# Splitting the hop epilogue into separate P and V items in the order that ScalarE and VectorE follow

A Trainium2 kernel in raw Bass, reviewed for correctness before it was run.

## The reference

~~~python
import numpy as np
import jax
import jax.numpy as jnp
def _softmax(x, axis=-1):
    return jax.nn.softmax(x, axis=axis)
def _gelu(x):
    return jax.nn.gelu(x, approximate=True)
def _silu(x):
    return jax.nn.silu(x)
def _sigmoid(x):
    return jax.nn.sigmoid(x)
def _layernorm(x, axis=-1, eps=1e-05):
    m = jnp.mean(x, axis=axis, keepdims=True)
    v = jnp.var(x, axis=axis, keepdims=True)
    return (x - m) / jnp.sqrt(v + eps)
def _scatter_add(tgt, idx, src, axis=0):
    return tgt.at[idx].add(src)
def _segment_sum(src, seg, n):
    return jax.ops.segment_sum(src, seg, n)
kernel_name = 'mk_gnn_resnorm_d1_gnn_r32_c59dbb'
def setup_inputs(seed: int=0):
    np.random.seed(seed)
    _w = jnp.asarray
    def _rec_inputs():
        import jax
        import jax.numpy as jnp
        _gk = jax.random.key(seed)
        x = -0.0003713 + 1 * jax.random.normal(jax.random.fold_in(_gk, 1), (3125, 256), jnp.float32)
        src = jax.random.randint(jax.random.fold_in(_gk, 2), (50000,), 0, 3125, jnp.int32)
        dst = jax.random.randint(jax.random.fold_in(_gk, 3), (50000,), 0, 3125, jnp.int32)
        _o = jnp.argsort(dst, stable=True)
        src = src[_o]
        dst = dst[_o]
        edge_type_8 = jax.random.randint(jax.random.fold_in(_gk, 12), (50000,), 0, 8, jnp.int32)
        return (x, src, dst, edge_type_8)
    x, src, dst, edge_type_8 = _rec_inputs()
    def _L0_gnn_setup():
        import jax, jax.numpy as jnp
        import numpy as np
        N, E = (50000, 25000)
        IN = HID = OUT = 256
        K = 3
        def _gcn_norm(edge_index, num_nodes):
            row, col = (edge_index[0], edge_index[1])
            deg = jax.ops.segment_sum(jnp.ones((edge_index.shape[1],), jnp.float32), col, num_segments=num_nodes)
            dis = jnp.where(deg > 0, jax.lax.rsqrt(jnp.maximum(deg, 1.0)), 0.0)
            return dis[row] * dis[col]
        def _tagconv(x, src, dst, norm, W, b):
            out = x @ W[0]
            h = x
            for k in range(1, K + 1):
                msg = norm[:, None] * h[src]
                h = jax.ops.segment_sum(msg, dst, num_segments=x.shape[0])
                out = out + h @ W[k]
            return out + b
        key = jax.random.key(seed)
        ks = jax.random.split(key, 9)
        s = 0.02
        return {'x': jax.random.normal(ks[0], (N, IN), dtype=jnp.float32), 'edge_index': jax.random.randint(ks[1], (2, E), 0, N, dtype=jnp.int32), 'edge_type': jax.random.randint(ks[2], (E,), 0, 8, dtype=jnp.int32), 'W1': jax.random.normal(ks[3], (K + 1, IN, HID), dtype=jnp.float32) * s, 'b1': jnp.zeros((HID,), dtype=jnp.float32), 'W2': jax.random.normal(ks[4], (K + 1, HID, HID), dtype=jnp.float32) * s, 'b2': jnp.zeros((HID,), dtype=jnp.float32), 'W3': jax.random.normal(ks[5], (K + 1, HID, OUT), dtype=jnp.float32) * s, 'b3': jnp.zeros((OUT,), dtype=jnp.float32)}
    _L0_gnn_all = _L0_gnn_setup()
    _L0_gnn_in = {k: v for k, v in _L0_gnn_all.items() if k in ('W1', 'b1', 'W2', 'b2', 'W3', 'b3')}
    del _L0_gnn_all
    return {'x': x, 'src': src, 'dst': dst, 'edge_type_8': edge_type_8, 'L0_gnn_W1': _L0_gnn_in['W1'], 'L0_gnn_b1': _L0_gnn_in['b1'], 'L0_gnn_W2': _L0_gnn_in['W2'], 'L0_gnn_b2': _L0_gnn_in['b2'], 'L0_gnn_W3': _L0_gnn_in['W3'], 'L0_gnn_b3': _L0_gnn_in['b3']}
def reference(x, src, dst, edge_type_8, L0_gnn_W1, L0_gnn_b1, L0_gnn_W2, L0_gnn_b2, L0_gnn_W3, L0_gnn_b3):
    import jax
    import jax.numpy as jnp
    def _L0_gnn_ref(x, edge_index, edge_type, W1, b1, W2, b2, W3, b3):
        import jax, jax.numpy as jnp
        import numpy as np
        N, E = (50000, 25000)
        IN = HID = OUT = 256
        K = 3
        def _gcn_norm(edge_index, num_nodes):
            row, col = (edge_index[0], edge_index[1])
            deg = jax.ops.segment_sum(jnp.ones((edge_index.shape[1],), jnp.float32), col, num_segments=num_nodes)
            dis = jnp.where(deg > 0, jax.lax.rsqrt(jnp.maximum(deg, 1.0)), 0.0)
            return dis[row] * dis[col]
        def _tagconv(x, src, dst, norm, W, b):
            out = x @ W[0]
            h = x
            for k in range(1, K + 1):
                msg = norm[:, None] * h[src]
                h = jax.ops.segment_sum(msg, dst, num_segments=x.shape[0])
                out = out + h @ W[k]
            return out + b
        src, dst = (edge_index[0], edge_index[1])
        norm = _gcn_norm(edge_index, x.shape[0])
        h = jax.nn.relu(_tagconv(x, src, dst, norm, W1, b1))
        h = jax.nn.relu(_tagconv(h, src, dst, norm, W2, b2))
        return _tagconv(h, src, dst, norm, W3, b3)
    edge_index = jnp.stack([src, dst])
    x = _layernorm(x + _L0_gnn_ref(x, edge_index, edge_type_8, L0_gnn_W1, L0_gnn_b1, L0_gnn_W2, L0_gnn_b2, L0_gnn_W3, L0_gnn_b3), axis=-1)
    return x
_drawn_inputs = setup_inputs
def setup_inputs(seed=0):
    import zlib
    import numpy as np
    out = dict(_drawn_inputs(seed))
    spreads = {'L0_gnn_b1': (0.0, 0.544), 'L0_gnn_b2': (0.0, 0.1), 'L0_gnn_b3': (0.0, 0.1)}
    factors = {'L0_gnn_W1': 3.608}
    for name, (base, spread) in spreads.items():
        noise = np.random.default_rng([zlib.crc32(name.encode()), seed]).standard_normal(out[name].shape)
        drawn = base * np.exp(spread * noise) if base else spread * noise
        out[name] = jnp.asarray(drawn.astype(out[name].dtype))
    for name, factor in factors.items():
        out[name] = (out[name] * factor).astype(out[name].dtype)
    return out
~~~

## The kernel before

This version passed the check below.

Parts that the change does not touch are left out, as marked.

~~~python
from contextlib import ExitStack
import concourse.bass as bass
from concourse import mybir
P = 128
N = 3125
E = 50000
F = 256
NT = 25
NP = NT * P
TAIL = N - (NT - 1) * P
GW = 11
NG = 285
BG = 95
NQ = 3
KEYS = NT * GW
WIN = 256
GRAN = 16
NR = 12
BV = 8
NO = 3
NB = 3
FAR = 10000.0
RB = 4
SC = 2048.0
SV = 16.0
EPS = 1e-5
XL = 2 * NT + 16
NCH = -(-E // P)
PT = 9
LOW = 2.0 ** -10
HIGH = 60000.0
AMAX = 87.5
NAM = 4 * NT
ALU = mybir.AluOpType
ACT = mybir.ActivationFunctionType
AX = mybir.AxisListType
# ... lines 37 to 64 left out
def general_path(nc, x, edges, Ws, bb, vd, out, A8, bank, cst, dg, w, g, lnb, identf, onesf, S, s_msg):
# ... lines 66 to 103 left out
    DG = bank[7]
# ... lines 105 to 117 left out
    op("dve", lambda e: e.tensor_scalar(dg[:, 1, :], dg[:, 0, :], 1.0, None, ALU.max))
    op("act", lambda e: e.activation(dg[:, 2, :], dg[:, 1, :], ACT.Sqrt))
    op("dve", lambda e: e.reciprocal(dg[:, 3, :], dg[:, 1, :]))
    op("dve", lambda e: e.tensor_scalar(dg[:, 4, :], dg[:, 0, :], 1.0, None, ALU.min))
    op("dve", lambda e: e.tensor_tensor(cst[:, 0, :], dg[:, 3, :], dg[:, 4, :], ALU.mult))
    op("dve", lambda e: e.reciprocal(dg[:, 5, :], dg[:, 2, :]))
    op("dve", lambda e: e.tensor_tensor(dg[:, 6, :], dg[:, 5, :], dg[:, 1, :], ALU.mult))
    op("dve", lambda e: e.tensor_tensor(dg[:, 7, :], dg[:, 6, :], dg[:, 2, :], ALU.add))
    op("dve", lambda e: e.tensor_scalar(cst[:, 2, :], dg[:, 7, :], 0.5, None, ALU.mult))
    op("dve", lambda e: e.reciprocal(cst[:, 3, :], cst[:, 2, :]))
    wt, wu = w[:, 0, :], w[:, 1, :]
    gt, xt = g[:, 0, :], g[:, 1, :]
# ... lines 130 to 135 left out
    def project(L, k, t, acc, first):
        for c in range(2):
            op("pe", lambda e, c=c: e.matmul(acc, gTs[:, c, t * P:(t + 1) * P], Wf[:, c, k, :],
                                             start=(first and c == 0), stop=False, skip_group_check=True))
    def v_out(t, acc, b):
        op("dve", lambda e: e.tensor_scalar(wt, acc, cst[:, 0, t:t + 1], None, ALU.mult))
        op("sp", lambda e: e.dma_start(vd[b][t * P:(t + 1) * P, :], wt), 16)
    op("dve", lambda e: e.memset(xt, 0.0))
    for t in range(NT):
        op("sp", lambda e, t=t: e.dma_start(xt[0:rows(t), :], x[t * P:t * P + rows(t), :]), 16)
        op("dve", lambda e, t=t: e.tensor_scalar(gt, xt, cst[:, 2, t:t + 1], None, ALU.mult))
        turned(t)
    for L in range(3):
# ... lines 149 to 155 left out
        for k in (2, 1, 0):
            for q in range(NQ):
# ... lines 158 to 163 left out
                def hop_dve(e, i, n0, q=q):
                    e.wait_ge(S["s_ld"], i + n0 + 1)
                    e.tensor_copy(smi[:, 0:1], srcI[:, bass.ds(i, 1)])
                    e.tensor_scalar(sm[:, 0:1], dstF[:, bass.ds(i, 1)], float(-q * PT * P), None,
                                    ALU.add).then_inc(S["s_lp"], 1)
                    e.wait_ge(S["s_lp"], 2 * i + n0 + n0 - NCH + 1)
                    e.tensor_scalar(oh, iot, sm[:, 0:1], None, ALU.is_equal).then_inc(S["s_lp"], 1)
                def hop_pool(e, i, n0, ms=s_msg[loops[0] - 1], src=vd[(k + 1) % 2 if k < 2 else 1]):
                    e.wait_ge(S["s_lp"], 2 * i + n0 + n0 - NCH + 1)
                    e.sem_inc(S["s_pl"], 1)
# ... lines 174 to 183 left out
                for t in tiles:
                    acc = accs[t]
                    if k > 0:
                        v_out(t, acc, k % 2)
                        continue
                    if L < 2:
                        op("dve", lambda e, L=L, t=t: e.tensor_scalar(wt, bb[:, L, :], cst[:, 2, t:t + 1], None,
                                                                      ALU.mult))
                        op("dve", lambda e, acc=acc: e.tensor_tensor(wu, acc, wt, ALU.add))
                        op("dve", lambda e: e.tensor_scalar(gt, wu, 0.0, None, ALU.max))
                        turned(t)
                        continue
                    op("sp", lambda e, t=t: e.dma_start(xt[0:rows(t), :], x[t * P:t * P + rows(t), :]), 16)
                    op("dve", lambda e, t=t, acc=acc: e.scalar_tensor_tensor(wt, acc, cst[:, 3, t:t + 1],
                                                                             bb[:, 2, :], ALU.mult, ALU.add))
                    op("dve", lambda e: e.tensor_tensor(wu, wt, xt, ALU.add))
                    ln = lnb[:, 0, :]
                    op("dve", lambda e: e.bn_stats(ln[:, 0:6], wu))
                    op("dve", lambda e: e.bn_aggr(ln[:, 6:8], ln[:, 0:6]))
                    op("dve", lambda e: e.tensor_scalar(ln[:, 7:8], ln[:, 7:8], EPS, None, ALU.add))
                    op("act", lambda e: e.activation(ln[:, 8:9], ln[:, 7:8], ACT.Sqrt))
                    op("dve", lambda e: e.reciprocal(ln[:, 9:10], ln[:, 8:9]))
                    op("dve", lambda e: e.scalar_tensor_tensor(ln[:, 10:11], ln[:, 9:10], ln[:, 7:8], ln[:, 8:9],
                                                               ALU.mult, ALU.add))
                    op("dve", lambda e: e.reciprocal(ln[:, 11:12], ln[:, 10:11]))
                    op("dve", lambda e: e.tensor_scalar(ln[:, 9:10], ln[:, 11:12], 2.0, None, ALU.mult))
                    op("dve", lambda e: e.tensor_scalar(gt, wu, ln[:, 6:7], ln[:, 9:10], ALU.subtract, ALU.mult))
                    op("sp", lambda e, t=t: e.dma_start(out[t * P:t * P + rows(t), :], gt[0:rows(t), :]), 16)
    def run(eng, name):
        turn = 0
        for n, (who, fn, inc) in enumerate(line):
            if n == 0:
                if name == who:
                    fn(eng)
                turn = 1
                continue
            if who == "loop":
                if name in fn:
                    eng.wait_ge(S["s_turn"], turn)
                    with eng.Fori(0, NCH) as i:
                        fn[name](eng, i, inc * NCH)
                    if name == "pe":
                        eng.wait_ge(S["s_ld"], (inc + 1) * NCH + 1)
                        eng.sem_inc(S["s_turn"], 1)
                turn += 1
                continue
            if who == name:
                eng.wait_ge(S["s_turn"], turn)
                fn(eng).then_inc(S["s_turn"], inc)
            turn += inc
        eng.wait_ge(S["s_turn"], turn)
    return run
def groups_of(t):
    last = [-1] + [min(NG - 1, (P * (i + 1) - 1) // GW) for i in range(NT)]
    return list(range(last[t] + 1, last[t + 1] + 1)) if t < NT else []
def trailing(sched):
    out = []
    for it in sched:
        if it[0] == "P" and it[1:3] == (0, 2):
            t = it[3]
            gs = [("B", gi) for gi in groups_of(t + 1)]
            out += gs[:3] + ([("P", 0, 2, t - 1)] if t else []) + gs[3:]
            if t == NT - 1:
                out.append(it)
        else:
            out.append(it)
    return out
def bass_tag_gnn_layernorm(nc, x, table, heads, edges, Ws, bs, vd, degd, out):
    TRAIL = trailing(schedule())
    SCHED = schedule()
    pe_no, v_no, t_no = {}, {}, {}
    for it in SCHED:
        if it[0] == "T":
            t_no[it[1:]] = len(t_no)
        else:
            pe_no[it[1:]] = len(pe_no)
            if it[2] > 0:
                v_no[it[1:]] = len(v_no)
    vbuf = {(L, k): (L + 3 - k) % 2 for L in range(3) for k in (3, 2, 1)}
    with ExitStack() as ctx:
        def sb(name, shape, dt):
            return ctx.enter_context(nc.sbuf_tensor(name, shape, dt))
        def ps(name, shape, dt):
            return ctx.enter_context(nc.psum_tensor(name, shape, dt))
        def sem(name):
            return ctx.enter_context(nc.semaphore(name))
        A8 = sb("A8", [P, NT, NP], F8)
        V = [sb(f"V{i}", [P, NT, 512], F16) for i in range(2)]
        gT = sb("gT", [P, NT, 2, 2, P], F16)
        Whl = sb("Whl", [P, 3, 2, 4, 512], F16)
        bb = sb("bb", [P, 3, F], F32)
        identf = sb("identf", [P, P], F32)
        KBk = sb("KBk", [P, 2 * NG], F32)
        KBb = sb("KBb", [P, 2 * NG + BV], F16)
        dgw = sb("dgw", [BG, NQ, GW], F32)
        dgT = sb("dgT", [NT, P], F32)
        iotaK = sb("iotaK", [P, KEYS + 1], F16)
        thr = sb("thr", [P, 2, NQ], F32)
        cnt = sb("cnt", [P, 4], F32)
        idx = sb("idx", [P, 4], I32)
        dg = sb("dg", [P, 8, NT], F32)
        cst = sb("cst", [P, 5, NT], F32)
        xr = sb("xr", [P, RB, F], F32)
        t1 = sb("t1", [P, RB, F], F32)
        t2 = sb("t2", [P, 2, F], F32)
        w = sb("w", [P, RB, F], F32)
# ... lines 290 to 292 left out
        stat = sb("stat", [P, 12 * NT + 3], F32)
        ast = sb("ast", [P, NAM], F32)
        chk = sb("chk", [P, 40], F32)
        want = sb("want", [1, 4], F32)
# ... lines 297 to 300 left out
        Wsc = v1[:, 4096:8192].bitcast(F32).rearrange("p (m n) -> p m n", m=8)
        w12 = Whl[:, 1:3, :, :, :].rearrange("p l c k n -> p (l c k n)")
        OB = w12[:, 0:NO * P * BV].rearrange("p (r j v) -> p r j v", r=NO, v=BV)
        OK = w12[:, 3072:3072 + NR * 276].rearrange("p (r e) -> p r e", r=NR)
        iotaB = w12[:, 7168:7168 + P * BV].rearrange("p (j v) -> p j v", v=BV)
        g1 = gT[:, :, :, :, :].rearrange("p a b c d -> p (a b c d)")
        H = g1[:, 0:6250].bitcast(I32)
        junk = g1[:, 6256:6256 + N]
        G = g1[:, 9472:9472 + 3072].bitcast(I32).rearrange("p (q s e) -> p q s e", q=NQ, s=2)
        tmi = w[:, 0:2, :]
        tmf = t1
        bank = [ps(f"pb{i}", [P, 512], F32) for i in range(8)]
        PB = bank[0:NB]
        TB = bank[3:5]
        BB = bank[5:7]
        names = ("s_h s_w s_b s_cst s_cnt s_idx s_gat s_wk s_ki s_kt s_kb s_oh s_vis s_ev s_ob s_dw s_dr s_dz s_dt s_wq s_wi s_deg s_dg s_sq s_cs "
                 "s_whi s_wp s_x s_ps s_a1 s_d1 s_a2 s_v s_gx s_g s_tp s_th s_tl s_z s_ln s_sd s_o s_dd s_st s_ck s_pk s_flag s_turn s_lp s_ld s_pl").split()
        S = {n: sem(n) for n in names}
        s_xl = [sem(f"s_xl{i}") for i in range(RB)]
        s_ol = [sem(f"s_ol{i}") for i in range(RB)]
        s_msg = [sem(f"s_msg{i}") for i in range(9 * NQ)]
        s_gl = [sem(f"s_gl{i}") for i in range(NQ)]
        block = ctx.enter_context(nc.Block())
        general = general_path(nc, x, edges, Ws, bb, vd, out, A8, bank, cst, dg, w, g, lnb, identf, onesf, S, s_msg)
        def ending(eng, name):
            eng.wait_ge(S["s_flag"], 1)
# ... lines 327 to 330 left out
        def _(sp):
# ... lines 332 to 338 left out
            for i in range(RB):
                sp.dma_start(xr[:, i, :], x[i * P:(i + 1) * P, :]).then_inc(s_xl[i], 16)
            for L in range(3):
                sp.dma_start(bb[:, L, :], bs[L].rearrange("(a n) -> a n", a=1).broadcast_to([P, F])).then_inc(S["s_b"], 16)
            sp.wait_ge(S["s_dw"], NQ)
            sp.dma_start(degd[0:NG * GW].rearrange("(q p w) -> p q w", q=NQ, w=GW), dgw[:, :, :])\
              .then_inc(S["s_dr"], 16)
            sp.wait_ge(S["s_dr"], 16)
# ... lines 347 to 350 left out
            for i in range(RB, XL):
                if i < NT + RB:
                    sp.wait_ge(S["s_gx"], i - RB + 1)
                elif i < NT + 16 + RB:
                    sp.wait_ge(S["s_wq"], 3 * (i - RB - NT) + 3)
                else:
                    sp.wait_ge(S["s_z"], i - RB - NT - 16 + 1)
                if NT <= i < NT + 16:
                    L, c, k = 1 + (i - NT) // 8, (i - NT) // 4 % 2, (i - NT) % 4
                    sp.dma_start(xr[:, i % RB, :], Ws[L][k, c * P:(c + 1) * P, :]).then_inc(s_xl[i % RB], 16)
                    continue
                t = i if i < NT else i - NT - 16
                sp.dma_start(xr[0:rows(t), i % RB, :], x[t * P:t * P + rows(t), :]).then_inc(s_xl[i % RB], 16)
                if i - NT - 16 - RB >= 0:
                    store(i - NT - 16 - RB)
# ... lines 366 to 371 left out
        def _(pool):
# ... lines 373 to 379 left out
            pool.iota(iotaK[:, :], pattern=[[1, KEYS + 1]], base=-5, channel_multiplier=0,
                      allow_small_or_imprecise_dtypes=True).then_inc(S["s_cst"], 1)
            pool.memset(KBb[:, 2 * NG:2 * NG + BV], -1.0).then_inc(S["s_cst"], 1)
            pool.memset(dgT[:, :], 0.0).then_inc(S["s_dz"], 1)
            pool.memset(want[:, 0:1], float(E)).then_inc(S["s_cst"], 1)
            pool.memset(want[:, 1:2], 0.0).then_inc(S["s_cst"], 1)
            pool.memset(want[:, 2:3], 15.0).then_inc(S["s_cst"], 1)
            pool.memset(onesf[:, :], 1.0).then_inc(S["s_cst"], 1)
            pool.memset(A8[:, :, (NG - 1) * GW:NP], 0.0).then_inc(S["s_cst"], 1)
            pool.wait_ge(S["s_cst"], 1)
            pool.affine_select(out=identf[:, :], in_=identf[:, :], compare_op=ALU.not_equal, fill=1.0, base=0,
# ... lines 391 to 395 left out
            pool.wait_ge(S["s_w"], 32)
            hl = Whl[:, 0].rearrange("p c k n -> p (c k) n")
            pool.tensor_scalar(Wsc, Wraw, SV * SC, None, ALU.mult).then_inc(S["s_wp"], 1)
            pool.wait_ge(S["s_whi"], 1)
            pool.wait_ge(S["s_wp"], 1)
            pool.tensor_scalar(Wraw, hl[:, :, 0:F], SC, None, ALU.mult).then_inc(S["s_wp"], 1)
            pool.wait_ge(S["s_wp"], 2)
            pool.tensor_tensor(hl[:, :, F:512], Wsc, Wraw, ALU.subtract).then_inc(S["s_wp"], 1)
            for i in range(16):
                L, c, k = 1 + i // 8, i // 4 % 2, i % 4
                raw = xr[:, (NT + i) % RB, :]
                pool.wait_ge(S["s_wi"], i + 1)
                pool.tensor_scalar(raw, raw, SV * SC, None, ALU.mult).then_inc(S["s_wq"], 1)
                pool.tensor_scalar(wtmp[:, :], Whl[:, L, c, k, 0:F], SC, None, ALU.mult).then_inc(S["s_wq"], 1)
                pool.wait_ge(S["s_wq"], 3 * i + 2)
                pool.tensor_tensor(Whl[:, L, c, k, F:512], raw, wtmp[:, :], ALU.subtract).then_inc(S["s_wq"], 1)
                pool.wait_ge(S["s_wq"], 3 * i + 3)
            ending(pool, "pool")
        @block.scalar
        def _(act):
            act.wait_ge(S["s_w"], 32)
            act.activation(Whl[:, 0].rearrange("p c k n -> p (c k) n")[:, :, 0:F], Wraw, ACT.Copy,
                           scale=SV).then_inc(S["s_whi"], 1)
            act.wait_ge(S["s_cst"], 12)
            def columns(gi):
                n = min(GW, N - gi * GW)
                act.wait_ge(S["s_vis"], gi + 1)
                act.activation(A8[:, :, gi * GW:gi * GW + n],
                               BB[gi % 2][:, 0:KEYS].rearrange("p (a w) -> p a w", w=GW)[:, :, 0:n],
                               ACT.Copy, saturate=False).then_inc(S["s_ev"], 1)
            for gi in groups_of(0):
                columns(gi)
            act.wait_ge(S["s_dg"], 2)
            act.activation(dg[:, 2, :], dg[:, 1, :], ACT.Sqrt).then_inc(S["s_sq"], 1)
            act.wait_ge(S["s_cs"], 1)
            def g_first(t):
                r = rows(t)
                act.wait_ge(s_xl[t % RB], 16 * (t // RB + 1))
                if t >= RB:
                    act.wait_ge(S["s_tp"], t - RB + 1)
                act.activation(g[:, t % RB, :], xr[:, t % RB, :], ACT.Copy,
                               scale=cst[:, 2, t:t + 1]).then_inc(S["s_gx"], 1)
            g_first(0)
            g_first(1)
            g_first(2)
            for it in TRAIL:
                if it[0] == "B":
                    columns(it[1])
                    continue
                if it[0] == "T":
                    _, L, t = it
                    j = t_no[(L, t)]
                    act.wait_ge(S["s_tp"], j + 1)
                    act.activation(gT[:, t, :, 0, :], TB[j % 2][:, 0:F].rearrange("p (c m) -> p c m", c=2),
                                   ACT.Copy, scale=1.0 / SC).then_inc(S["s_th"], 1)
                    if L == 0 and t + 3 < NT:
                        g_first(t + 3)
                    continue
                _, L, k, t = it
                e = pe_no[(L, k, t)]
                act.wait_ge(S["s_ps"], e + 1)
                if e >= RB:
                    act.wait_ge(S["s_d1"], e - RB + 1)
                lo = PB[e % NB][:, F:512]
                if k > 0:
                    sc = cst[:, 0, t:t + 1]
                elif L < 2:
                    sc = 1.0 / SV
                else:
                    sc = cst[:, 4, t:t + 1]
                act.activation(t1[:, e % RB, :], lo, ACT.Copy, scale=sc).then_inc(S["s_a1"], 1)
                if k > 0:
                    v = v_no[(L, k, t)]
                    act.wait_ge(S["s_d1"], e + 1)
                    act.activation(V[vbuf[(L, k)]][:, t, 0:F], w[:, e % RB, :], ACT.Copy,
                                   scale=1.0 / SC).then_inc(S["s_a2"], 1)
                    if (L, k) == (0, 1) and t < 16:
                        i = NT + t
                        act.wait_ge(s_xl[i % RB], 16 * (i // RB + 1))
                        act.wait_ge(S["s_vis"], NG)
                        act.activation(Whl[:, 1 + t // 8, t // 4 % 2, t % 4, 0:F], xr[:, i % RB, :], ACT.Copy,
                                       scale=SV).then_inc(S["s_wi"], 1)
                elif L == 2:
                    act.wait_ge(S["s_ln"], t + 1)
                    act.activation(lnb[:, t % RB, 8:9], lnb[:, t % RB, 7:8], ACT.Sqrt).then_inc(S["s_sd"], 1)
            ending(act, "act")
        @block.tensor
        def _(pe):
            pe.wait_ge(S["s_cst"], 12)
            def build(gi):
                if gi >= 2:
                    pe.wait_ge(S["s_ev"], gi - 1)
                pe.wait_ge(S["s_ob"], 2 * gi // BV + 1)
                for k in range(2):
                    vis = 2 * gi + k
                    pe.wait_ge(S["s_oh"], vis + 1)
                    mm = pe.matmul(BB[gi % 2][:, 0:KEYS], OB[:, vis // BV % NO, :, vis % BV],
                                   OK[:, vis % NR, 0:KEYS], start=(k == 0), stop=(k == 1))
                mm.then_inc(S["s_vis"], 1)
            for q in range(NQ):
                pe.wait_ge(S["s_ki"], q + 1)
                if q:
                    pe.wait_ge(S["s_kb"], 2 * q)
                for m in range(4):
                    src = tmf[0:BG, 2 + m // 2, (m % 2) * P:(m % 2 + 1) * P]
                    mm = pe.transpose(bank[7][:, m * P:m * P + BG], src, identf[0:BG, 0:BG])
                mm.then_inc(S["s_kt"], 1)
            for gi in groups_of(0):
                build(gi)
            pe.wait_ge(S["s_dt"], 32)
            pe.transpose(bank[7][:, 0:NT], dgT[:, :], identf[0:NT, 0:NT]).then_inc(S["s_deg"], 1)
            pe.wait_ge(S["s_wp"], 3)
            for it in SCHED:
                if it[0] == "T":
                    _, L, t = it
                    j = t_no[(L, t)]
                    if L == 0:
                        pe.wait_ge(S["s_gx"], t + 1)
                    else:
                        pe.wait_ge(S["s_g"], j - NT + 1)
                    if j >= 2:
                        pe.wait_ge(S["s_tl"], j - 1)
# ... lines 518 to 520 left out
                    mm.then_inc(S["s_tp"], 1)
                    continue
                _, L, k, t = it
                e = pe_no[(L, k, t)]
                if e >= NB:
                    pe.wait_ge(S["s_d1"], e - NB + 1)
                if (L, k, t) == (1, 3, 0):
                    pe.wait_ge(S["s_wq"], 48)
# ... lines 529 to 531 left out
                for c in range(2):
                    pe.matmul(acc[:, :], gT[:, t, c, 0, :], Whl[:, L, c, k, :], start=(c == 0), stop=False,
                              skip_group_check=True)
                    mm = pe.matmul(acc[:, F:512], gT[:, t, c, 1, :], Whl[:, L, c, k, 0:F], start=False,
                                   stop=(k == 3 and c == 1), skip_group_check=True)
                if k < 3:
                    src = V[vbuf[(L, k + 1)]]
                    coming = groups_of(t + 1) if (L, k) == (0, 2) else []
                    if (L, k) == (0, 2):
                        pe.wait_ge(S["s_ev"], groups_of(t)[-1] + 1)
                    for a in range(NT):
                        if a % 2 == 0 and a // 2 < len(coming):
                            build(coming[a // 2])
                        if t == 0:
                            pe.wait_ge(S["s_v"], v_no[(L, k + 1, a)] + 1)
                        mm = pe.matmul(acc[:, :], A8[:, a, t * P:(t + 1) * P], src[:, a, :], start=False,
                                       stop=(a == NT - 1), skip_group_check=True)
# ... lines 549 to 559 left out
        def _(dve):
# ... lines 561 to 563 left out
            for q in range(NQ):
                dve.tensor_scalar(junk[0:BG, :], H16[0:BG, :], thr[0:BG, 0, q:q + 1], None, ALU.is_lt, ALU.add,
                                  accum_out=cnt[0:BG, q:q + 1]).then_inc(S["s_cnt"], 1)
                dve.wait_ge(S["s_cnt"], q + 1)
                dve.tensor_scalar(idx[0:BG, q:q + 1], cnt[0:BG, q:q + 1], -1.0, 0.0, ALU.add,
                                  ALU.max).then_inc(S["s_idx"], 1)
            kk = 0
# ... lines 571 to 576 left out
            for q in range(NQ):
# ... lines 578 to 585 left out
                link(dve.tensor_scalar(bi, s_, P - 1, None, ALU.bitwise_and))
                link(dve.tensor_copy(t1[0:BG, 3, :], bi))
                link(dve.tensor_scalar(dl, d_, thr[0:BG, 1, q:q + 1], None, ALU.subtract))
                link(dve.tensor_tensor(sq, dl, dl, ALU.mult))
                link(dve.tensor_scalar(t1[0:BG, 0, :], sq, 25.5, FAR, ALU.is_gt, ALU.mult))
                link(dve.scalar_tensor_tensor(t1[0:BG, 1, :], ai, float(GW), dl, ALU.mult, ALU.add))
                dve.tensor_tensor(t1[0:BG, 2, :], t1[0:BG, 0, :], t1[0:BG, 1, :], ALU.add).then_inc(S["s_ki"], 1)
                if q:
                    dve.wait_ge(S["s_dw"], q)
                for i in range(GW):
                    last = dve.tensor_scalar(junk[0:BG, i * WIN:(i + 1) * WIN], dl, float(i - 5), None, ALU.is_equal, ALU.add,
                                             accum_out=dgw[:, q, i:i + 1])
                last.then_inc(S["s_dw"], 1)
# ... lines 599 to 604 left out
            def onehots(gi):
                if 2 * gi % BV == 0:
# ... lines 607 to 609 left out
                    if i >= NO:
                        dve.wait_ge(S["s_vis"], (i - NO + 1) * BV // 2)
                    dve.tensor_tensor(OB[:, i % NO, :, :], iotaB,
                                      KBb[:, BV * i:BV * (i + 1)].unsqueeze(1).broadcast_to([P, P, BV]),
                                      ALU.is_equal).then_inc(S["s_ob"], 1)
                for k in range(2):
                    vis = 2 * gi + k
                    if vis >= NR:
                        dve.wait_ge(S["s_vis"], (vis - NR) // 2 + 1)
                    dve.tensor_scalar(OK[:, vis % NR, 0:KEYS], iotaK[:, 0:KEYS], KBk[:, vis:vis + 1], None,
                                      ALU.is_equal).then_inc(S["s_oh"], 1)
# ... lines 621 to 634 left out
            dl_(dve.tensor_scalar(dg[:, 4, :], dg[:, 0, :], 1.0, None, ALU.min))
            dl_(dve.tensor_tensor(cst[:, 0, :], dg[:, 3, :], dg[:, 4, :], ALU.mult))
            dl_(dve.tensor_scalar(cst[:, 1, :], cst[:, 0, :], SC, None, ALU.mult))
            dve.wait_ge(S["s_sq"], 1)
            dl_(dve.reciprocal(dg[:, 5, :], dg[:, 2, :]))
            dl_(dve.tensor_tensor(dg[:, 6, :], dg[:, 5, :], dg[:, 1, :], ALU.mult))
            dl_(dve.tensor_tensor(dg[:, 7, :], dg[:, 6, :], dg[:, 2, :], ALU.add))
            dl_(dve.tensor_scalar(cst[:, 2, :], dg[:, 7, :], 0.5 * SC, None, ALU.mult))
            dl_(dve.reciprocal(dg[:, 5, :], dg[:, 7, :]))
            dl_(dve.tensor_scalar(cst[:, 3, :], dg[:, 5, :], 2.0 / SV, None, ALU.mult))
            dve.tensor_scalar(cst[:, 4, :], dg[:, 5, :], 2.0 / (SV * SC), None, ALU.mult).then_inc(S["s_cs"], 1)
            dve.wait_ge(S["s_cs"], 1)
            dve.wait_ge(S["s_b"], 48)
            nst = nam = 0
            def largest(col, ap, axis):
                nonlocal nst
                dve.tensor_reduce(stat[:, col:col + 1], ap, axis, ALU.max,
                                  apply_absolute_value=True).then_inc(S["s_st"], 1)
                nst += 1
            def verdict(part):
                if part == 0:
                    verdict_maxima()
                elif part == 1:
                    verdict_ranges()
                else:
                    dve.wait_ge(S["s_pk"], 2)
                    dl_(dve.tensor_copy(chk[0:1, 24:27], bank[7][0:1, 128:131]))
                    dl_(dve.tensor_tensor(chk[0:1, 28:31], chk[0:1, 24:27], want[:, 0:3], ALU.not_equal))
                    dve.tensor_reduce(flag[:, 0:1], chk[0:1, 28:31], AX.X, ALU.max).then_inc(S["s_flag"], 1)
            def verdict_maxima():
                assert nam == NAM
                dve.wait_ge(S["s_st"], nst)
                dl_(dve.tensor_reduce(chk[:, 0:12], stat[:, 0:12 * NT].rearrange("p (m t) -> p m t", t=NT), AX.X,
                                      ALU.max))
                dl_(dve.tensor_copy(chk[:, 12:15], stat[:, 12 * NT:12 * NT + 3]))
                dl_(dve.tensor_reduce(chk[:, 15:16], dg[:, 0, :], AX.X, ALU.add))
                dl_(dve.tensor_reduce(chk[:, 17:18], ast[:, :], AX.X, ALU.max))
                dve.tensor_scalar(chk[:, 16:17], chk[:, 17:18], AMAX, None, ALU.is_ge).then_inc(S["s_ck"], 1)
            def verdict_ranges():
                dve.wait_ge(S["s_pk"], 1)
                dl_(dve.tensor_reduce(chk[0:15, 18:19], bank[7][0:15, 0:P], AX.X, ALU.max))
                dl_(dve.tensor_scalar(chk[0:15, 19:20], chk[0:15, 18:19], LOW, None, ALU.is_ge))
                dl_(dve.tensor_scalar(chk[0:15, 20:21], chk[0:15, 18:19], HIGH, None, ALU.is_le))
                dve.tensor_tensor(chk[0:15, 21:22], chk[0:15, 19:20], chk[0:15, 20:21],
                                  ALU.mult).then_inc(S["s_ck"], 1)
            for it in TRAIL:
                if it[0] == "B":
                    onehots(it[1])
                    continue
                if it[0] == "T":
                    _, L, t = it
                    j = t_no[(L, t)]
                    dve.wait_ge(S["s_th"], j + 1)
                    dve.scalar_tensor_tensor(gT[:, t, :, 1, :], gT[:, t, :, 0, :], -SC,
                                             TB[j % 2][:, 0:F].rearrange("p (c m) -> p c m", c=2),
                                             ALU.mult, ALU.add).then_inc(S["s_tl"], 1)
                    if L:
                        largest(9 * NT + j, gT[:, t, :, 0, :], AX.XY)
                    continue
                _, L, k, t = it
                e = pe_no[(L, k, t)]
                hi = PB[e % NB][:, 0:F]
                we = w[:, e % RB, :]
                if k > 0:
                    dve.wait_ge(S["s_a1"], e + 1)
                    v = v_no[(L, k, t)]
                    vb = V[vbuf[(L, k)]]
                    if (L, k) == (0, 1):
                        largest(v_no[(0, 3, t)], vb[:, t, 0:F], AX.X)
                    dve.scalar_tensor_tensor(we, hi, cst[:, 1, t:t + 1], t1[:, e % RB, :], ALU.mult,
                                             ALU.add).then_inc(S["s_d1"], 1)
                    dve.wait_ge(S["s_a2"], v + 1)
                    dve.scalar_tensor_tensor(vb[:, t, F:512], vb[:, t, 0:F], -SC, we, ALU.mult,
                                             ALU.add).then_inc(S["s_v"], 1)
                    if (L, k) not in ((0, 3), (0, 2)):
                        largest(v, vb[:, t, 0:F], AX.X)
                    if (L, k) == (0, 1):
                        largest(9 * NT + t, gT[:, t, :, 0, :], AX.XY)
                        v2 = v_no[(0, 2, t)]
                        largest(v2, V[vbuf[(0, 2)]][:, t, 0:F], AX.X)
                    if (L, k) == (1, 1) and t < 3:
                        largest(12 * NT + t, Whl[:, t].rearrange("p c k n -> p (c k) n")[:, :, 0:F], AX.XY)
                    if k < 3 and (L, k) not in ((0, 2), (0, 1)) and nam < NAM:
                        a_, i_ = nam // 4, nam % 4
                        dve.tensor_reduce(ast[:, nam:nam + 1], A8[:, a_, 800 * i_:800 * i_ + 800].bitcast(U8), AX.X,
                                          ALU.max).then_inc(S["s_st"], 1)
                        nam += 1
                        nst += 1
                elif L < 2:
                    j = t_no[(L + 1, t)]
                    dve.wait_ge(S["s_a1"], e + 1)
                    dl_(dve.scalar_tensor_tensor(t2[:, t % 2, :], bb[:, L, :], cst[:, 2, t:t + 1],
                                                 t1[:, e % RB, :], ALU.mult, ALU.add))
                    dve.scalar_tensor_tensor(we, hi, SC / SV, t2[:, t % 2, :], ALU.mult,
                                             ALU.add).then_inc(S["s_d1"], 1)
                    dve.wait_ge(S["s_d1"], e + 1)
                    dve.wait_ge(S["s_tp"], j - RB + 1)
                    dve.tensor_scalar(g[:, j % RB, :], we, 0.0, None, ALU.max).then_inc(S["s_g"], 1)
                else:
                    i = NT + 16 + t
                    if t in (10, 15, 20):
                        verdict((t - 10) // 5)
                    dve.wait_ge(s_xl[i % RB], 16 * (i // RB + 1))
                    r = rows(t)
                    dve.tensor_tensor(t2[:, t % 2, :], xr[:, i % RB, :], bb[:, 2, :], ALU.add).then_inc(S["s_z"], 1)
                    dve.wait_ge(S["s_a1"], e + 1)
                    dve.scalar_tensor_tensor(we, hi, cst[:, 3, t:t + 1], t1[:, e % RB, :], ALU.mult,
                                             ALU.add).then_inc(S["s_d1"], 1)
                    dve.wait_ge(S["s_d1"], e + 1)
                    dve.wait_ge(S["s_z"], t + 1)
                    dl_(dve.tensor_tensor(we, we, t2[:, t % 2, :], ALU.add))
                    ln = lnb[:, t % RB, :]
                    dl_(dve.bn_stats(ln[:, 0:6], we))
                    dl_(dve.bn_aggr(ln[:, 6:8], ln[:, 0:6]))
                    dve.tensor_scalar(ln[:, 7:8], ln[:, 7:8], EPS, None, ALU.add).then_inc(S["s_ln"], 1)
                    dve.wait_ge(S["s_sd"], t + 1)
                    dl_(dve.reciprocal(ln[:, 9:10], ln[:, 8:9]))
                    dl_(dve.scalar_tensor_tensor(ln[:, 10:11], ln[:, 9:10], ln[:, 7:8], ln[:, 8:9], ALU.mult, ALU.add))
                    dl_(dve.reciprocal(ln[:, 11:12], ln[:, 10:11]))
                    dl_(dve.tensor_scalar(ln[:, 9:10], ln[:, 11:12], 2.0, None, ALU.mult))
                    if t >= RB:
                        dve.wait_ge(s_ol[t % RB], 16 * (t // RB))
                    dve.tensor_scalar(g[:, t % RB, :], we, ln[:, 6:7], ln[:, 9:10], ALU.subtract,
                                      ALU.mult).then_inc(S["s_o"], 1)
            ending(dve, "dve")
def kernel(**inputs):
    import numpy as _np
    import concourse.bacc as _bacc
# ... lines 763 to 779 left out
    ap = {k: nc.dram_tensor("in_" + k, v.shape, _mybir.dt.from_np(v.dtype), kind="ExternalInput").ap()
          for k, v in arrays.items()}
    out = nc.dram_tensor("out_0", (N, F), _mybir.dt.float32, kind="ExternalOutput").ap()
    degd = nc.dram_tensor("degd", (NG * GW,), _mybir.dt.float32, kind="Internal").ap()
    vd = [nc.dram_tensor(f"vd{i}", (NP, F), _mybir.dt.float32, kind="Internal").ap() for i in range(2)]
# ... lines 785 to 789 left out
~~~

## The change

The epilogue of each tile with k > 0 is cut in two: a P item evacuates the PSUM bank into `w`, and a V item forms the fp16 high and low halves in `V`. `trailing` places the V items so that ScalarE and VectorE have other work while one half waits for the other. In the first hop that means more one-hot groups, and in the k = 3 stages the next tile's P item. PE keeps its own order from `SCHED`, and the arithmetic and buffers are unchanged.

~~~diff
--- before.py
+++ after.py
@@ -237,17 +237,31 @@
     last = [-1] + [min(NG - 1, (P * (i + 1) - 1) // GW) for i in range(NT)]
     return list(range(last[t] + 1, last[t + 1] + 1)) if t < NT else []
 def trailing(sched):
     out = []
+    held = None
     for it in sched:
-        if it[0] == "P" and it[1:3] == (0, 2):
-            t = it[3]
+        if it[0] == "T":
+            out.append(it)
+            continue
+        L, k, t = it[1:]
+        if (L, k) == (0, 2):
+            if held:
+                out.append(held)
+                held = None
             gs = [("B", gi) for gi in groups_of(t + 1)]
-            out += gs[:3] + ([("P", 0, 2, t - 1)] if t else []) + gs[3:]
+            before = ("P", 0, 2, t - 1), ("V", 0, 2, t - 1)
+            out += gs[:3] + ([before[0]] if t else []) + gs[3:5] + ([before[1]] if t else []) + gs[5:]
             if t == NT - 1:
-                out.append(it)
-        else:
-            out.append(it)
+                out += [it, ("V",) + it[1:]]
+            continue
+        out.append(it)
+        if held:
+            out.append(held)
+        held = ("V",) + it[1:] if k > 0 else None
+        if held and k < 3:
+            out.append(held)
+            held = None
     return out
 def bass_tag_gnn_layernorm(nc, x, table, heads, edges, Ws, bs, vd, degd, out):
     TRAIL = trailing(schedule())
     SCHED = schedule()
@@ -450,10 +464,22 @@
                                    ACT.Copy, scale=1.0 / SC).then_inc(S["s_th"], 1)
                     if L == 0 and t + 3 < NT:
                         g_first(t + 3)
                     continue
-                _, L, k, t = it
+                what, L, k, t = it
                 e = pe_no[(L, k, t)]
+                if what == "V":
+                    v = v_no[(L, k, t)]
+                    act.wait_ge(S["s_d1"], e + 1)
+                    act.activation(V[vbuf[(L, k)]][:, t, 0:F], w[:, e % RB, :], ACT.Copy,
+                                   scale=1.0 / SC).then_inc(S["s_a2"], 1)
+                    if (L, k) == (0, 1) and t < 16:
+                        i = NT + t
+                        act.wait_ge(s_xl[i % RB], 16 * (i // RB + 1))
+                        act.wait_ge(S["s_vis"], NG)
+                        act.activation(Whl[:, 1 + t // 8, t // 4 % 2, t % 4, 0:F], xr[:, i % RB, :], ACT.Copy,
+                                       scale=SV).then_inc(S["s_wi"], 1)
+                    continue
                 act.wait_ge(S["s_ps"], e + 1)
                 if e >= RB:
                     act.wait_ge(S["s_d1"], e - RB + 1)
                 lo = PB[e % NB][:, F:512]
@@ -463,20 +489,9 @@
                     sc = 1.0 / SV
                 else:
                     sc = cst[:, 4, t:t + 1]
                 act.activation(t1[:, e % RB, :], lo, ACT.Copy, scale=sc).then_inc(S["s_a1"], 1)
-                if k > 0:
-                    v = v_no[(L, k, t)]
-                    act.wait_ge(S["s_d1"], e + 1)
-                    act.activation(V[vbuf[(L, k)]][:, t, 0:F], w[:, e % RB, :], ACT.Copy,
-                                   scale=1.0 / SC).then_inc(S["s_a2"], 1)
-                    if (L, k) == (0, 1) and t < 16:
-                        i = NT + t
-                        act.wait_ge(s_xl[i % RB], 16 * (i // RB + 1))
-                        act.wait_ge(S["s_vis"], NG)
-                        act.activation(Whl[:, 1 + t // 8, t // 4 % 2, t % 4, 0:F], xr[:, i % RB, :], ACT.Copy,
-                                       scale=SV).then_inc(S["s_wi"], 1)
-                elif L == 2:
+                if k == 0 and L == 2:
                     act.wait_ge(S["s_ln"], t + 1)
                     act.activation(lnb[:, t % RB, 8:9], lnb[:, t % RB, 7:8], ACT.Sqrt).then_inc(S["s_sd"], 1)
             ending(act, "act")
         @block.tensor
@@ -690,37 +705,39 @@
                                              ALU.mult, ALU.add).then_inc(S["s_tl"], 1)
                     if L:
                         largest(9 * NT + j, gT[:, t, :, 0, :], AX.XY)
                     continue
-                _, L, k, t = it
+                what, L, k, t = it
                 e = pe_no[(L, k, t)]
                 hi = PB[e % NB][:, 0:F]
                 we = w[:, e % RB, :]
                 if k > 0:
-                    dve.wait_ge(S["s_a1"], e + 1)
                     v = v_no[(L, k, t)]
                     vb = V[vbuf[(L, k)]]
-                    if (L, k) == (0, 1):
-                        largest(v_no[(0, 3, t)], vb[:, t, 0:F], AX.X)
-                    dve.scalar_tensor_tensor(we, hi, cst[:, 1, t:t + 1], t1[:, e % RB, :], ALU.mult,
-                                             ALU.add).then_inc(S["s_d1"], 1)
+                if what == "V":
                     dve.wait_ge(S["s_a2"], v + 1)
                     dve.scalar_tensor_tensor(vb[:, t, F:512], vb[:, t, 0:F], -SC, we, ALU.mult,
                                              ALU.add).then_inc(S["s_v"], 1)
                     if (L, k) not in ((0, 3), (0, 2)):
                         largest(v, vb[:, t, 0:F], AX.X)
                     if (L, k) == (0, 1):
                         largest(9 * NT + t, gT[:, t, :, 0, :], AX.XY)
-                        v2 = v_no[(0, 2, t)]
-                        largest(v2, V[vbuf[(0, 2)]][:, t, 0:F], AX.X)
+                        largest(v_no[(0, 2, t)], V[vbuf[(0, 2)]][:, t, 0:F], AX.X)
                     if (L, k) == (1, 1) and t < 3:
                         largest(12 * NT + t, Whl[:, t].rearrange("p c k n -> p (c k) n")[:, :, 0:F], AX.XY)
-                    if k < 3 and (L, k) not in ((0, 2), (0, 1)) and nam < NAM:
+                    if k < 3 and L > 0 and nam < NAM:
                         a_, i_ = nam // 4, nam % 4
                         dve.tensor_reduce(ast[:, nam:nam + 1], A8[:, a_, 800 * i_:800 * i_ + 800].bitcast(U8), AX.X,
                                           ALU.max).then_inc(S["s_st"], 1)
                         nam += 1
                         nst += 1
+                    continue
+                if k > 0:
+                    if (L, k) == (0, 1):
+                        largest(v_no[(0, 3, t)], vb[:, t, 0:F], AX.X)
+                    dve.wait_ge(S["s_a1"], e + 1)
+                    dve.scalar_tensor_tensor(we, hi, cst[:, 1, t:t + 1], t1[:, e % RB, :], ALU.mult,
+                                             ALU.add).then_inc(S["s_d1"], 1)
                 elif L < 2:
                     j = t_no[(L + 1, t)]
                     dve.wait_ge(S["s_a1"], e + 1)
                     dl_(dve.scalar_tensor_tensor(t2[:, t % 2, :], bb[:, L, :], cst[:, 2, t:t + 1],
~~~

## The check

The check is the build for the chip, then a run in the instruction-level simulator with its race detector on. The run must end, and the outputs must be finite and agree with the reference within bounds. The ways it can end:

A. it passes
B. a data race: two accesses to the same memory (SBUF, PSUM or DRAM) that nothing orders, a PSUM bank conflict among them
C. a semaphore race: a wait that different increments can meet, or an increment or clear that is not ordered with a wait and can change what the wait sees
D. deadlock or hang: instructions wait on each other for ever, whether the build finds the cycle, the simulator stops, or the run times out
E. NaN or inf turns up in an output or on the way
F. wrong values: finite, but they differ from the reference by more than the check allows
G. a read of memory that was never written or still holds another tile's data, or an access out of bounds
H. the build refuses the kernel: no space, an operand or instruction that the hardware rules do not allow, or a check of the builder such as low-precision accumulation
I. the chip stops the program with an error

## The review, before the run

**Least trusted place: the flush of `held` in `trailing`, where a k = 3 stage hands over to k = 2.** ScalarE and VectorE both walk `TRAIL`; PE walks `SCHED`. For any P item other than (0, 2) the new code runs `out.append(it)` first and only then `if held: out.append(held)`. V(L,3,t) therefore always lands behind the next P item.

For L = 0 the next P after P(0,3,24) is P(0,2,0). That branch appends `held` before anything else, so the handover is sound.

For L = 1 and 2 there is no such branch. `schedule()` is not shown, but dependencies fix the point that matters. P(1,3,t) multiplies `gT[:, t, c, 0, :]`, which needs T(1,t), which needs P(0,0,t). Once the last P(1,3,·) is issued, no P(0,0,·) remains, so the next P is P(1,2,0). Taking ascending tiles, `TRAIL` reads P(1,3,24), V(1,3,23), P(1,2,0), V(1,3,24), V(1,2,0).

The three engines at that point:
- PE in P(1,2,0) has t == 0 and executes `pe.wait_ge(S["s_v"], v_no[(L, k + 1, a)] + 1)` for each a. `v_no[(1,3,24)]` is 3·25 + 24 = 99, so it needs `s_v` ≥ 100. V(1,3,23) is the hundredth less one, so `s_v` stands at 99.
- ScalarE in P(1,2,0) waits at `act.wait_ge(S["s_ps"], e + 1)`. With 75 + 50 earlier P items, e = 125 and it needs 126. PE gives that increment only when this P item finishes.
- VectorE in P(1,2,0) waits at `dve.wait_ge(S["s_a1"], e + 1)`, which ScalarE has not given.

The missing `s_v` increment sits in VectorE's V(1,3,24), behind its blocked P item. The `s_a2` increment that V needs is behind ScalarE's blocked P item as well. The cycle is PE → VectorE → ScalarE → PE. No other shown line raises `s_v`, and a different tile order leaves the count at 99 all the same. The old code did V inside its own P item, so it had no such cycle.

**Checked and found safe before that point**
- `w[:, e % RB, :]`, four slots: written by P(e) on VectorE, read by V(e) on both engines. V(e) always precedes P(e+2) in `TRAIL`, and VectorE's V waits on `s_a2`, so ScalarE's read of the slot is complete by P(e+4).
- VectorE's own read of `we` in V: ordered through `s_d1` → ScalarE → `s_a2`.
- `t1`: ScalarE still waits for `s_d1` ≥ e − RB + 1.
- PSUM `PB[e % NB]`: VectorE still waits on `s_a1` before reading `hi`, and PE waits on `s_d1` ≥ e − NB + 1. The V items touch no PSUM.
- First hop: V(0,2,t−1) follows P(0,2,t−1) and up to two more groups on both engines. The one-hots that PE and `columns` need before ScalarE reaches its own V(0,2,t−1) are ahead of VectorE's V wait. At t = 24 both P and V of tile 24 are emitted before P(0,1,0).
- V order equals `v_no` order and P order equals `pe_no` order, so the `s_a2`, `s_v`, `s_d1` and `s_a1` counts keep their meaning.
- `largest(v_no[(0, 3, t)], ...)` now precedes the `s_a1` wait. It still precedes the `s_d1` increment that lets ScalarE overwrite that slice.
- `nam`: the condition `L > 0` in a V item with k < 3 matches the old exclusions and gives 4·25 = 100 = `NAM`, so the assert holds.
- The `Whl` copies for layers 1 and 2 keep their `s_xl` and `s_vis` waits and their place after the V write.
- Shapes, dtypes and scales are unchanged, so the build has nothing new to refuse.

Nothing earlier looks like a race, and the run should stop at the start of layer 1's k = 2 hop.

Chances: A 2%, B 1%, C 1%, D 94%, E 0.5%, F 0.5%, G 0.5%, H 0.3%, I 0.2%.

Forecast: D.

## The result

The version deadlocked.

~~~text
DeadlockException: Deadlock detected!
simulate(): machine quiescent with 52 timeline(s) still parked — deadlock:
  core 0 I-1013: parked on SemWait { wait: SyncWait { sync_type: semaphore, id: 146, ant_name: Some("s_flag"), wait_mode: sem_ge_imm, wait_value: Some(1), wait_reg: None }, receive_overhead_ns: 8 }
  core 0 I-151: parked on SemWait { wait: SyncWait { sync_type: semaphore, id: 138, ant_name: Some("s_z"), wait_mode: sem_ge_imm, wait_value: Some(1), wait_reg: None }, receive_overhead_ns: 0 }
  core 0 I-17802: parked on SemWait { wait: SyncWait { sync_type: semaphore, id: 129, ant_name: Some("s_a1"), wait_mode: sem_ge_imm, wait_value: Some(126), wait_reg: None }, receive_overhead_ns: 7 }
  core 0 I-17804: parked on DeviceAcquire { device: Engine { engine: DVE, component: WAIT_STAGE }, role: OTHER, parts: DeviceParts { mask: 65535, mode: 0 } }
  core 0 I-17805: parked on DeviceAcquire { device: Engine { engine: DVE, component: WAIT_STAGE }, role: OTHER, parts: DeviceParts { mask: 65535, mode: 0 } }
  core 0 I-17807: parked on DeviceAcquire { device: Engine { engine: DVE, component: WAIT_STAGE }, role: OTHER, parts: DeviceParts { mask: 65535, mode: 0 } }
  core 0 I-17808: parked on DeviceAcquire { device: Engine { engine: DVE, component: WAIT_STAGE }, role: OTHER, parts: DeviceParts { mask: 65535, mode: 0 } }
  core 0 I-17809: parked on DeviceAcquire { device: Engine { engine: DVE, component: WAIT_STAGE }, role: OTHER, parts: DeviceParts { mask: 65535, mode: 0 } }
  core 0 I-17811: parked on DeviceAcquire { device: Engine { engine: DVE, component: WAIT_STAGE }, role: OTHER, parts: DeviceParts { mask: 65535, mode: 0 } }
  core 0 I-17813: parked on DeviceAcquire { device: Engine { engine: DVE, component: WAIT_STAGE }, role: OTHER, parts: DeviceParts { mask: 65535, mode: 0 } }
  core 0 I-17814: parked on DeviceAcquire { device: Engine { engine: DVE, component: WAIT_STAGE }, role: OTHER, parts: DeviceParts { mask: 65535, mode: 0 } }
  core 0 I-17820: parked on DeviceAcquire { device: Engine { engine: DVE, component: ISSUE_QUEUE }, role: OTHER, parts: DeviceParts { mask: 65535, mode: 0 } }
  core 0 I-2853: parked on SemWait { wait: SyncWait { sync_type: semaphore, id: 128, ant_name: Some("s_ps"), wait_mode: sem_ge_imm, wait_value: Some(126), wait_reg: None }, receive_overhead_ns: 4 }
  core 0 I-8426: parked on DeviceAcquire { device: Engine { engine: PE, component: WAIT_STAGE }, role: OTHER, parts: DeviceParts { mask: 65535, mode: 0 } }
  core 0 I-8426: parked on SemWait { wait: Sy
~~~

## The repair

A later version passed the same check. Against the failing version:

~~~diff
--- before.py
+++ after.py
@@ -238,22 +238,22 @@
     return list(range(last[t] + 1, last[t + 1] + 1)) if t < NT else []
 def trailing(sched):
     out = []
     held = None
     for it in sched:
         if it[0] == "T":
             out.append(it)
             continue
         L, k, t = it[1:]
+        if k == 2 and held:
+            out.append(held)
+            held = None
         if (L, k) == (0, 2):
-            if held:
-                out.append(held)
-                held = None
             gs = [("B", gi) for gi in groups_of(t + 1)]
             before = ("P", 0, 2, t - 1), ("V", 0, 2, t - 1)
             out += gs[:3] + ([before[0]] if t else []) + gs[3:5] + ([before[1]] if t else []) + gs[5:]
             if t == NT - 1:
                 out += [it, ("V",) + it[1:]]
             continue
         out.append(it)
         if held:
             out.append(held)
~~~

## Why

**The fault.** ScalarE and VectorE walk `TRAIL`, and PE walks `SCHED`. The new `trailing` runs `out.append(it)` for the current P item and only afterwards `if held:` / `out.append(held)`. A V item left over from a k = 3 stage therefore lands behind the next P item, unless that item is a (0, 2) one. That is harmless between two k = 3 tiles. It fails where the next P item is the first k = 2 tile, because that tile needs every V half of the k = 3 stage.

The (0, 2) branch flushes `held` first, so layer 0 is safe. Layers 1 and 2 have no such flush. At the end of layer 1's k = 3 stage the list reads P(1,3,24), P(1,2,0), V(1,3,24), apart from V(1,3,23), which was flushed behind P(1,3,24) or earlier.

**The numbers.** Layer 0 has 4·25 = 100 P items and the (1,3) stage has 25, so P(1,2,0) has e = 125 and its waits ask for 126. The V items of (0,3), (0,2) and (0,1) number 75, so the V items of (1,3) take numbers 75 to 99. All 25 are needed, which makes 100, but only 99 have been issued ahead of the block.

**Code order and waiters.**
- PE, in P(1,2,0), comes to `pe.wait_ge(S["s_v"], v_no[(L, k + 1, a)] + 1)` because t == 0. For the last V item this asks for `s_v` ≥ 100. The increment of `s_ps` for this item can come only after those matmuls; its line is among those left out.
- ScalarE has P(1,2,0) first and V(1,3,24) after it. In P(1,2,0) it stops at `act.wait_ge(S["s_ps"], e + 1)`, which the tool prints as `s_ps`, wait value 126. It has not issued the `s_a1` increment of that item, nor the `s_a2` increment of V(1,3,24).
- VectorE has the same order. It stops at `dve.wait_ge(S["s_a1"], e + 1)`, printed as `s_a1`, wait value 126. The missing `s_v` increment is in V(1,3,24), further on in its stream.

So PE waits for VectorE, VectorE for ScalarE, and ScalarE for PE. The other named waits follow from this. SP waits for `s_z` ≥ 1 at i = NT + 16 + RB = 45, which only layer 2's last stage raises. The wait on `s_flag` is the one in `ending`, whose increment VectorE issues later still. The entries on the DVE `WAIT_STAGE` and `ISSUE_QUEUE` have later instruction numbers than I-17802, which fits work queued behind it.

**The repair.** The lines `if k == 2 and held:`, `out.append(held)`, `held = None`, placed before the (0, 2) branch, put the leftover V item ahead of the first k = 2 P item in all three layers. V(1,3,24) then runs before either engine waits on P(1,2,0), `s_v` reaches 100, and PE can go on. This removes the cycle itself and does not hide it. Taking the three flush lines out of the (0, 2) branch changes nothing, since the new test covers that case. No other line differs.

**Not settled.** The printed message is cut off at PE's `SemWait`, so the name `s_v` and the value 100 come from the code and not from the tool. `schedule()` is left out; that P(1,2,0) directly follows the last (1,3) tile rests on data dependencies and agrees with both printed 126s. The same cycle in layer 2 was never reached in the failing run.

## On a chip

Yes: each engine runs its own instruction stream and waits on semaphores, so the same cycle would leave PE, ScalarE and VectorE waiting for ever, and the execute would end in a timeout. This rests on the code and on the Trainium skill's "Debugging Trainium Hangs", which names an unsatisfiable set of semaphore waits as a cause of kernel hangs; not run on a chip.

## The review in hindsight

The review was right, and it placed the fault at the stage and wait value the tool later printed. The deciding step was to compare the branches of `trailing` at the k = 3 to k = 2 handover: "That branch appends `held` before anything else" for (0, 2), whereas "For L = 1 and 2 there is no such branch."

It then wrote out the order around P(1,2,0), worked out e = 125 from 75 + 50 earlier P items, and followed one blocked wait per engine until the cycle closed. It handled the missing `schedule()` soundly, by arguing from what P(1,3,t) needs, and said that tile order does not change the count of 99.

Its chain "PE → VectorE → ScalarE → PE" fits the printed waits on `s_a1` and `s_ps`. Its claims about slots and banks are consistent with the later version passing the same check, though the failing run stopped too early to test the later layers.

## What to carry to other kernels

When an epilogue is split and its second half is deferred behind the next work item, check every boundary where that next item needs the deferred half, in every layer and not only in the one with a special branch. At each boundary, write out the order on each engine and compare the count that has been issued before the first blocking wait with the count that wait needs. Two engines that walk a reordered list while a third keeps the original order need this check at each place where the lists differ.
